# A change to a kernel

A Trainium2 kernel in Tile. Each change is traced through the code before it is run; then its result is given, and at the end why.

## The inputs

From the reference program:

~~~python
kernel_name = 'mk_seq_postln_d1_jaxref_r8_8416f4'
_drawn_inputs = setup_inputs
def setup_inputs(seed: int=0):
    np.random.seed(seed)
    _w = jnp.asarray
    def _L0_attn_setup():
        import jax, jax.numpy as jnp
        import numpy as np
        INFTY_APPROX = 1e+30
        ROTARY_BASE = 10000.0
        D_HEAD = 128
        def rope(x, base=ROTARY_BASE):
            *_, length, width = x.shape
            half = width // 2
            positions = jnp.arange(length)[:, None].astype(jnp.float32)
            ang_freqs = jnp.power(base, -jnp.arange(half) / half)[None, :]
            radians = positions * ang_freqs
            cos = jnp.cos(radians).astype(x.dtype)[None, None]
            sin = jnp.sin(radians).astype(x.dtype)[None, None]
            even, odd = jnp.split(x, 2, axis=-1)
            return jnp.concatenate([even * cos - odd * sin, even * sin + odd * cos], axis=-1)
        key = jax.random.key(seed)
        ks = jax.random.split(key, 5)
        B, T, M, H, D = (2, 256, 128, 8, D_HEAD)
        x = jax.random.normal(ks[0], (B, T, M), dtype=jnp.float32)
        scale = M ** (-0.5)
        wq = jax.random.normal(ks[1], (M, H, D), dtype=jnp.float32) * scale
        wk = jax.random.normal(ks[2], (M, H, D), dtype=jnp.float32) * scale
        wv = jax.random.normal(ks[3], (M, H, D), dtype=jnp.float32) * scale
        wo = jax.random.normal(ks[4], (H, D, M), dtype=jnp.float32) * scale
        return {'x': x, 'wq': wq, 'wk': wk, 'wv': wv, 'wo': wo}
    _L0_attn_in = _L0_attn_setup()
    def _L0_ffn_setup():
        import jax, jax.numpy as jnp
        import numpy as np
        EPS = 1e-12
        def rms_norm(t, gamma):
            n = jnp.maximum(jnp.linalg.norm(t, axis=-1, keepdims=True), EPS)
            scale = jnp.sqrt(jnp.asarray(t.shape[-1], t.dtype))
            return t / n * scale * gamma
        key = jax.random.key(seed)
        ks = jax.random.split(key, 4)
        b, s, d = (4, 512, 128)
        e, t = (8, 64)
        hidden = 4 * d
        return {'x': jax.random.normal(ks[0], (b, s, d), dtype=jnp.float32), 'gamma_x': jnp.ones((d,), dtype=jnp.float32), 'gamma_slot': jnp.ones((d,), dtype=jnp.float32), 'slot_embeds': jax.random.normal(ks[1], (e, t, d), dtype=jnp.float32), 'w1': jax.random.normal(ks[2], (d, hidden), dtype=jnp.float32) * (1.0 / np.sqrt(d)), 'w2': jax.random.normal(ks[3], (hidden, d), dtype=jnp.float32) * (1.0 / np.sqrt(hidden))}
    _L0_ffn_in = _L0_ffn_setup()
    _d = {'L0_attn_x': _L0_attn_in['x'], 'L0_attn_wq': _L0_attn_in['wq'], 'L0_attn_wk': _L0_attn_in['wk'], 'L0_attn_wv': _L0_attn_in['wv'], 'L0_attn_wo': _L0_attn_in['wo'], 'L0_ffn_gamma_x': _L0_ffn_in['gamma_x'], 'L0_ffn_gamma_slot': _L0_ffn_in['gamma_slot'], 'L0_ffn_slot_embeds': _L0_ffn_in['slot_embeds'], 'L0_ffn_w1': _L0_ffn_in['w1'], 'L0_ffn_w2': _L0_ffn_in['w2']}
    _x0 = _d['L0_attn_x']
    _d['L0_attn_x'] = jax.random.normal(jax.random.fold_in(jax.random.key(seed), 1), (8, 1024, 128), dtype=_x0.dtype)
    del _x0
    return _d
def setup_inputs(seed=0):
    import zlib
    import numpy as np
    out = dict(_drawn_inputs(seed))
    spreads = {'L0_ffn_gamma_x': (1.0, 0.2), 'L0_ffn_gamma_slot': (1.0, 0.2)}
    factors = {}
    for name, (base, spread) in spreads.items():
        noise = np.random.default_rng([zlib.crc32(name.encode()), seed]).standard_normal(out[name].shape)
        drawn = base * np.exp(spread * noise) if base else spread * noise
        out[name] = jnp.asarray(drawn.astype(out[name].dtype))
    for name, factor in factors.items():
        out[name] = (out[name] * factor).astype(out[name].dtype)
    return out
~~~

## The kernel

This version passes the check below. Lines that stand in the diff are not repeated here, as marked.

~~~python
from contextlib import ExitStack
import numpy as np
import concourse.bass as bass
import concourse.tile as tile
from concourse import mybir
from concourse._compat import with_exitstack
F32 = mybir.dt.float32
F32R = mybir.dt.float32r
BF16 = mybir.dt.bfloat16
AF = mybir.ActivationFunctionType
ALU = mybir.AluOpType
AX = mybir.AxisListType
B, T, M, H = 8, 1024, 128, 8
NB = T // 128
E, ET = 8, 64
HID = 512
@with_exitstack
def attn_ffn_kernel(ctx, tc, x, wq, wk, wv, wo, gamma_x, gamma_slot, slot_embeds, w1, w2,
                    cosd, sind, identd, maskd, out):
    nc = tc.nc
# ... lines 21 to 27 stand in the diff
    def mm(o, a, b, start, stop=False):
        PE.matmul(o, a, b, start=start, stop=stop, skip_group_check=True)
    def mm3(o, a, b, start, stop):
# ... lines 31 to 38 stand in the diff
        S.copy(hi, src)
        V.tensor_tensor(lo, src, f(hi), ALU.subtract)
    def split_p(src, hi, lo):
        S.copy(hi, src)
        G.tensor_tensor(lo, src, f(hi), ALU.subtract)
    ident = const([128, 128], F32, "ident")
    nc.sync.dma_start(ident, identd)
    identb = const([128, 128], BF16, "identb")
    maskb = const([128, 128], BF16, "maskb")
    V.tensor_copy(identb, ident)
    cos2 = const([128, T], F32, "cos2")
    sin2 = const([128, T], F32, "sin2")
    w1h, w1l = const([128, HID], F32R, "w1h"), const([128, HID], F32R, "w1l")
    w2h, w2l = const([128, 4, 128], F32R, "w2h"), const([128, 4, 128], F32R, "w2l")
    seh, sel = const([128, E * ET], F32R, "seh"), const([128, E * ET], F32R, "sel")
    wqk = [(const([128, H * 128], F32R, n + "h"), const([128, H * 128], F32R, n + "l")) for n in ("wq", "wk")]
    Wh, Wl = const([128, H * 128], F32R, "Wh"), const([128, H * 128], F32R, "Wl")
    mhalf = const([128, NB], F32, "mhalf")
# ... lines 57 to 66 stand in the diff
        return t
    xT = {}
    x0 = load_x(0)
    for i, (wsrc, scale) in enumerate(((wq, 1.0 / 128.0), (wk, None))):
        t = wp.tile([128, 2, T], F32, name=f"wload{i}", tag="rot" if i == 0 else "t2")
        t = t[:, 0, :]
        nc.sync.dma_start(t, wsrc.rearrange("m h d -> m (h d)"))
        if scale is not None:
            V.tensor_scalar(t, t, scale, None, ALU.mult)
        split_v(t, wqk[i][0], wqk[i][1])
    nc.sync.dma_start(cos2, cosd)
# ... lines 78 to 84 stand in the diff
        wot = wt[:, 2:4, :].rearrange("p a (b c) -> p (a b) c", c=128)
        wvT = fbuf("wvT")[:, 0:2, :].rearrange("p a c -> p (a c)")
        nc.scalar.dma_start(wvt, wv.rearrange("m h d -> m (h d)"))
        nc.scalar.dma_start(wot, wo.rearrange("h d m -> d h m"))
        for g in range(2):
            p = misc()
            for i in range(4):
                h = 4 * g + i
                PE.transpose(p[:, i * 128:(i + 1) * 128], wvt[:, h * 128:(h + 1) * 128], ident)
            V.tensor_copy(wvT[:, g * 512:(g + 1) * 512], p)
        for g in range(2):
            p = misc()
            for i in range(4):
                h = 4 * g + i
                mm(p[:, i * 128:(i + 1) * 128], wvT[:, h * 128:(h + 1) * 128], wot[:, h, :], i == 0, i == 3)
            split_v(p, Wh[:, g * 512:(g + 1) * 512], Wl[:, g * 512:(g + 1) * 512])
    def setup_ffn():
        fb = fbuf("fset")
        t = fb[:, 0, :]
        nc.sync.dma_start(t, w1)
        split_p(t, w1h, w1l)
        t = fb[:, 1, :].rearrange("p (n c) -> p n c", n=4)
        nc.sync.dma_start(t, w2.rearrange("(n p) d -> p n d", p=128))
        split_p(t, w2h, w2l)
        nc.sync.dma_start(gx, gamma_x.rearrange("(d o) -> d o", o=1))
        nc.sync.dma_start(gs, gamma_slot.rearrange("(d o) -> d o", o=1))
# ... lines 111 to 117 stand in the diff
        G.tensor_tensor(ss[:, 0:4], ss[:, 0:4], mhalf[:, 0:4], ALU.pow)
        for i in range(4):
            V.tensor_scalar(sq[:, i, :], se[:, i, :], ss[:, i:i + 1], None, ALU.mult)
# ... lines 121 to 127 stand in the diff
        split_p(s2, seh, sel)
# ... lines 129 to 148 stand in the diff
        hl = []
        def pe(g, st):
            if not hl:
                hl.append(wp.tile([128, T], F32R, name=f"xTh{b}", tag="xTh", bufs=1))
                hl.append(wp.tile([128, T], F32R, name=f"xTl{b}", tag="xTl", bufs=1))
                xT[b] = hl
            st.append(misc())
            for i in range(4):
                PE.transpose(st[0][:, i * 128:(i + 1) * 128], src()[:, 4 * g + i, :], ident)
        for g in range(2):
            st = []
            cs = slice(g * 512, (g + 1) * 512)
            at(t + g, lambda g=g, st=st: pe(g, st))
            at(t + g + 0.8, lambda cs=cs, st=st: S.copy(hl[0][:, cs], st[0]))
            at(t + g + 1.6, lambda cs=cs, st=st: V.tensor_tensor(hl[1][:, cs], st[0], f(hl[0])[:, cs], ALU.subtract))
    def proj(t0, t1, t2_, t3, b, h):
        hs = slice(h * 128, (h + 1) * 128)
        rt = []
        def pe(i, g, st):
            wh, wl = wqk[i]
            cs = slice(g * 512, (g + 1) * 512)
            st.append(misc())
            mm3(st[0], (wh[:, hs], wl[:, hs]), (xT[b][0][:, cs], xT[b][1][:, cs]), True, True)
        def rot(i, g, st):
            if not rt:
                rt.append(wp.tile([128, 2, T], F32, name=f"rot{b}_{h}", tag="rot", bufs=1))
                rt.append(wp.tile([128, 2, T], F32, name=f"t2{b}_{h}", tag="t2", bufs=1))
            cs = slice(g * 512, (g + 1) * 512)
            V.tensor_tensor(rt[0][:, i, cs], st[0], cos2[:, cs], ALU.mult)
            V.tensor_tensor(rt[1][:, i, cs], st[0], sin2[:, cs], ALU.mult)
        def dma():
            G.dma_start(rt[0][0:64], rt[1][64:128], accum_op=ALU.add)
            G.dma_start(rt[0][64:128], rt[1][0:64], accum_op=ALU.add)
        def shi(i, g):
            if (b, h) not in qk:
                qk[b, h] = (wp.tile([128, 2, T], F32R, name=f"qkh{b}_{h}", tag="qkh", bufs=2),
                            wp.tile([128, 2, T], F32R, name=f"qkl{b}_{h}", tag="qkl", bufs=2))
            cs = slice(g * 512, (g + 1) * 512)
            S.copy(qk[b, h][0][:, i, cs], rt[0][:, i, cs])
        def slo(i, g):
            hi, lo = qk[b, h]
            cs = slice(g * 512, (g + 1) * 512)
            G.tensor_tensor(lo[:, i, cs], rt[0][:, i, cs], f(hi)[:, i, cs], ALU.subtract)
        for n, (g, i) in enumerate(((0, 0), (0, 1), (1, 0), (1, 1))):
            st = []
            t = t0 + n * (t1 - t0) / 4
            at(t, lambda i=i, g=g, st=st: pe(i, g, st))
            at(t + 0.9, lambda i=i, g=g, st=st: rot(i, g, st))
            if n == 3:
                at(t + 2.4, dma)
            t = t2_ + n * (t3 - t2_) / 4
            at(t, lambda i=i, g=g: shi(i, g))
            at(t + 0.8, lambda i=i, g=g: slo(i, g))
    def uproj(t, b, h, g):
        cs = slice(h * 128, (h + 2) * 128)
        st = []
        def pe():
            st.append(misc())
            for i in range(2):
                js = slice((2 * g + i) * 128, (2 * g + i + 1) * 128)
                o = st[0][:, i * 256:(i + 1) * 256]
                mm(o, xT[b][0][:, js], Wh[:, cs], i == 0)
                mm(o, xT[b][0][:, js], Wl[:, cs], False)
                mm(o, xT[b][1][:, js], Wh[:, cs], False, True)
        def hi():
# ... lines 214 to 219 stand in the diff
        at(t, pe)
        at(t + 0.9, hi)
        at(t + 1.7, lo)
    def srows(t0, t1, b, h, c):
        k = 1 + c
        def row(i, t, dt):
            ib = 4 * c + i
            n = (ib + 1) * 128
            hn = n // k
            qs = slice(ib * 128, (ib + 1) * 128)
            w = max(hn, 256)
            p = []
            s = {}
            def pe(g):
                hi, lo = qk[b, h]
                p.append(misc())
                o = p[g][:, 0:w]
                ks = slice(g * hn, g * hn + w)
                mm(o, hi[:, 0, qs], hi[:, 1, ks], True)
                mm(o, hi[:, 0, qs], lo[:, 1, ks], False)
                mm(o, lo[:, 0, qs], hi[:, 1, ks], False, g < k - 1)
                if g == k - 1:
                    mm(p[g][:, hn - 128:hn], identb, maskb, False, True)
            def mx(g):
                if g == 0:
                    s["nm"] = wp.tile([128, 3], F32, name=f"nm{b}_{h}_{ib}", tag="nm", bufs=4)
                    s["l"] = wp.tile([128, 4], F32, name=f"l{b}_{h}_{ib}", tag="l", bufs=4)
                V.tensor_reduce(s["nm"][:, g:g + 1], p[g][:, 0:hn], AX.X, ALU.max, negate=True)
                if g == 1:
                    V.tensor_tensor(s["nm"][:, 2:3], s["nm"][:, 0:1], s["nm"][:, 1:2], ALU.min)
            def ex(g):
                if g == 0:
                    Pt[b, h, ib] = wp.tile([128, n], F32, name=f"P{b}_{h}_{ib}", tag=f"P{ib}", bufs=1)
                m = s["nm"][:, 2 * c:2 * c + 1]
                S.activation(Pt[b, h, ib][:, g * hn:(g + 1) * hn], p[g][:, 0:hn], AF.Exp, bias=m,
                             scale=1.0, accum_out=s["l"][:, g:g + 1])
            def rc():
                l = s["l"]
                if c:
                    V.tensor_tensor(l[:, 2:3], l[:, 0:1], l[:, 1:2], ALU.add)
                V.reciprocal(l[:, 3:4], l[:, 2 * c:2 * c + 1])
            def nrm():
                P = Pt[b, h, ib]
                G.tensor_scalar(P, P, s["l"][:, 3:4], 1.0, ALU.mult, ALU.mult)
            for g in range(k):
                at(t + g * dt / k, lambda g=g: pe(g))
                at(t + g * dt / k + 1.0, lambda g=g: mx(g))
            te = t + (k - 1) * dt / k + 1.9
            for g in range(k):
                at(te + 0.7 * g, lambda g=g: ex(g))
            te += 0.7 * k
            at(te + 0.4, rc)
            at(te + 0.8, nrm)
        wts = [max(2 * (4 * c + i + 1), 3) for i in range(4)]
        tot = float(sum(wts))
        t = t0
        for i in range(4):
# ... lines 277 to 290 stand in the diff
                c0 = 128 * i0
            s = {}
            def pe():
                s["p"] = misc()
                for slot, ib, j in blocks:
# ... lines 296 to 328 stand in the diff
            at(t + AVLAG, pm2)
# ... lines 330 to 571 stand in the diff
    prep_x(-30, 0, lambda: xs[0])
    proj(-28.0, -20.0, -16.0, -8.0, 0, 0)
    at(-20.0, setup_W)
    at(-5.0, setup_ffn)
    seq = [(b, h) for b in range(B) for h in range(H)]
    for n, (b, h) in enumerate(seq):
        t = n * TP
        if h == H - 3 and b + 1 < B:
            at(t, lambda b=b: xload(b + 1))
        if h == H - 2 and b + 1 < B:
            prep_x(t + 0.70 * TP, b + 1, lambda b=b: xs[b + 1])
        if n + 1 < len(seq):
            proj(t, t + 0.58 * TP, t + 0.64 * TP, t + 0.96 * TP, *seq[n + 1])
        if h % 2 == 0:
            for g, o in enumerate((0.27, 0.42, 0.55, 0.62)):
                uproj(t + o * TP, b, h, g)
        srows(t, t + 0.48 * TP, b, h, 0)
        srows(t + 0.5 * TP, t + 0.98 * TP, b, h, 1)
# ... lines 590 to 596 stand in the diff
        'L0_ffn_gamma_slot', 'L0_ffn_slot_embeds', 'L0_ffn_w1', 'L0_ffn_w2']
def _consts():
    f = np.arange(64, dtype=np.float32)
    freq = np.power(np.float32(10000.0), -f / np.float32(64)).astype(np.float32)
    rad = np.arange(T, dtype=np.float32)[None, :] * freq[:, None]
    c, s = np.cos(rad).astype(np.float32), np.sin(rad).astype(np.float32)
    cos2 = np.concatenate([c, c], 0)
    sin2 = np.concatenate([s, -s], 0)
    ident = np.eye(128, dtype=np.float32)
    i = np.arange(128)
    mask = np.where(i[None, :] > i[:, None], np.float32(-1e30), np.float32(0)).astype(mybir.dt.np(BF16))
    return {"cos2": cos2, "sin2": sin2, "identity": ident, "mask": mask}
def kernel(**inputs):
    import concourse.bacc as _bacc
    from concourse.bass_utils import run_bass_kernel_spmd as _run
    nc = _bacc.Bacc("TRN2", target_bir_lowering=False, num_devices=1)
    arrays, args = {}, []
    for name in _INS:
        a = np.ascontiguousarray(inputs[name])
        arrays[f"in_{name}"] = a
        args.append(nc.dram_tensor(f"in_{name}", a.shape, mybir.dt.from_np(a.dtype), kind="ExternalInput").ap())
    for name, a in _consts().items():
        a = np.ascontiguousarray(a)
        arrays[f"c_{name}"] = a
        args.append(nc.dram_tensor(f"c_{name}", a.shape, mybir.dt.from_np(a.dtype), kind="ExternalInput").ap())
    args.append(nc.dram_tensor("out_0", (B, T, M), F32, kind="ExternalOutput").ap())
    with tile.TileContext(nc, schedule_with_timeline_sim=True) as tc:
        attn_ffn_kernel(tc, *args)
    r = _run(nc, [arrays], core_ids=[0])
    return r.results[0]["out_0"]
~~~

## The check

Each version is built for the chip and then run in the instruction-level simulator with its race detector on. The run must end, and the outputs must be finite and agree with the reference within bounds. A version can fail by a data race, a semaphore race, a deadlock, NaN or inf, wrong values, a read of memory that it has not written, or a refusal by the build. The simulator fills memory that was never written with NaN and refuses most reads of bytes that still belong to an earlier tile. Tile gives a tile its slot at its first write; tiles of one tag take their slots in the order in which the code first writes them, while other ready work may be reordered; a deadlock over slots is found when the kernel is built. The race detector takes semaphore waits and drains, with what follows from them, as order. Queue order serves between TensorE's matmuls and transposes, except in the row-tile case below; on another engine it does not order a compute instruction's write after an earlier compute instruction's read, whatever the distance. It also counts as data races, when nothing orders them, two engines on one PSUM bank and 32-partition quadrant, reads included; two matmuls from different row tiles of one tiling mode into one bank and quadrant; and two Pool instructions in which different Q7 cores both read or both write the same 16 partitions, the cores being counted from each operand's start partition. A wait on an engine's compute instruction covers its earlier compute instructions. Most reads of SBUF or PSUM bytes last written under another tensor's name are refused, padding included.

## Change 1, to the kernel above

~~~diff
--- before.py
+++ after.py
@@ -21,7 +21,7 @@
     V, S, G, PE = nc.vector, nc.scalar, nc.gpsimd, nc.tensor
     cp = ctx.enter_context(tc.tile_pool(name="cp", bufs=1))
     wp = ctx.enter_context(tc.tile_pool(name="wp", bufs=1))
-    pm = ctx.enter_context(tc.tile_pool(name="pm", bufs=5, space=bass.MemoryType.PSUM))
+    pm = ctx.enter_context(tc.tile_pool(name="pm", bufs=6, space=bass.MemoryType.PSUM))
     ps = ctx.enter_context(tc.tile_pool(name="ps", bufs=1, space=bass.MemoryType.PSUM))
     def const(shape, dt, name):
         return cp.tile(shape, dt, name=name, tag=name)
@@ -31,8 +31,8 @@
         mm(o, a[0], b[0], start)
         mm(o, a[0], b[1], False)
         mm(o, a[1], b[0], False, stop)
-    def misc(dt=F32, name="pm"):
-        return pm.tile([128, 512], dt, name=name, tag="pm")
+    def misc(name="pm"):
+        return pm.tile([128, 512], F32, name=name, tag="pm")
     def f(t):
         return t.bitcast(F32)
     def split_v(src, hi, lo):
@@ -57,10 +57,8 @@
     G.memset(mhalf, -0.5)
     gx = const([128, 1], F32, "gx")
     gs = const([128, 1], F32, "gs")
-    t2h = [const([128, 512], F32R, f"t2h{i}") for i in range(2)]
-    t2l = [const([128, 512], F32R, f"t2l{i}") for i in range(2)]
-    for t in t2h + t2l:
-        V.memset(f(t)[:, 0:128], 0.0)
+    ones = const([128, 128], F32, "ones")
+    V.memset(ones, 1.0)
     def load_x(b):
         t = wp.tile([128, NB, 128], F32, name=f"x{b}", tag="x", bufs=1)
         nc.sync.dma_start(t, x[b].rearrange("(n p) d -> p n d", p=128))
@@ -78,7 +76,7 @@
     nc.sync.dma_start(sin2, sind)
     nc.sync.dma_start(maskb, maskd)
     def fbuf(name):
-        return wp.tile([128, 4, 512], F32, name=name, tag="fb", bufs=2)
+        return wp.tile([128, 4, 512], F32, name=name, tag="Ls", bufs=2)
     def setup_W():
         wt = fbuf("wt")
         wvt = wt[:, 0:2, :].rearrange("p a c -> p (a c)")
@@ -111,7 +109,7 @@
         se = fb[:, 2, :].rearrange("p (n c) -> p n c", n=4)
         nc.sync.dma_start(se, slot_embeds.rearrange("e t d -> (e t) d").rearrange("(n p) d -> p n d", p=128))
         sq = fb[:, 3, :].rearrange("p (n c) -> p n c", n=4)
-        ss = wp.tile([128, NB], F32, name="ss", tag="rs", bufs=2)
+        ss = wp.tile([128, NB], F32, name="ss", tag="ssw", bufs=1)
         V.tensor_tensor(sq, se, se, ALU.mult)
         V.tensor_reduce(ss[:, 0:4], sq, AX.X, ALU.add)
         V.tensor_scalar(ss[:, 0:4], ss[:, 0:4], 1e-24, 1.0 / 128.0, ALU.max, ALU.mult)
@@ -121,7 +119,7 @@
         p = misc()
         for i in range(4):
             PE.transpose(p[:, i * 128:(i + 1) * 128], sq[:, i, :], ident)
-        gg = wp.tile([128, 1], F32, name="gg", tag="nM", bufs=4)
+        gg = wp.tile([128, 1], F32, name="gg", tag="ssw2", bufs=1)
         V.tensor_tensor(gg, gx, gs, ALU.mult)
         s2 = fb[:, 2, :]
         V.tensor_scalar(s2, p, gg, None, ALU.mult)
@@ -129,20 +127,9 @@
     plan = []
     def at(t, fn):
         plan.append((t, len(plan), fn))
-    def combine(l, nm, n, key):
-        m = wp.tile([128, n], F32, name=f"cm{key}", tag="cm", bufs=2)
-        V.tensor_reduce(m, nm, AX.X, ALU.min)
-        e = wp.tile([128, n, 2], F32, name=f"ce{key}", tag="ce", bufs=2)
-        V.tensor_tensor(e, m[:, :, None].to_broadcast([128, n, 2]), nm, ALU.subtract)
-        S.activation(e, e, AF.Exp)
-        V.tensor_tensor(l, l, e, ALU.mult)
-        r = wp.tile([128, n], F32, name=f"cr{key}", tag="cr", bufs=2)
-        V.tensor_reduce(r, l, AX.X, ALU.add)
-        V.reciprocal(r, r)
-        V.tensor_tensor(e, e, r[:, :, None].to_broadcast([128, n, 2]), ALU.mult)
-        return e
     qk = {}
     u = {}
+    uf = {}
     Pt = {}
     Ot = {}
     def prep_x(t, b, src):
@@ -214,6 +201,9 @@
             u[b, h, g] = (wp.tile([128, 2, 256], F32R, name=f"uh{b}_{h}_{g}", tag=f"uh{g}", bufs=1),
                           wp.tile([128, 2, 256], F32R, name=f"ul{b}_{h}_{g}", tag=f"ul{g}", bufs=1))
             S.copy(u[b, h, g][0], st[0].rearrange("p (a c) -> p a c", a=2))
+            if g % 2:
+                uf[b, h, g] = wp.tile([128, 256], F32, name=f"uf{b}_{h}_{g}", tag=f"uf{g}", bufs=1)
+                S.copy(uf[b, h, g], st[0][:, 256:512])
         def lo():
             uh, ul = u[b, h, g]
             V.tensor_tensor(ul, st[0].rearrange("p (a c) -> p a c", a=2), f(uh), ALU.subtract)
@@ -277,14 +267,13 @@
             dt = (t1 - t0) * wts[i] / tot
             row(i, t, dt)
             t += dt
-    ctr = [0]
     def av(t0, t1, b, h, c):
         last = h == H - 1
         def group(jb, t):
             t2 = jb == 4 * c + 2
             if t2:
                 blocks = [(1, 4 * c + 3, jb + 1), (2, jb, jb), (3, 4 * c + 3, jb)]
-                c0 = 128
+                c0 = 256
             else:
                 i0 = max(0, jb - 4 * c)
                 blocks = [(i, 4 * c + i, jb) for i in range(i0, 4)]
@@ -296,33 +285,27 @@
                     PE.transpose(s["p"][:, slot * 128:(slot + 1) * 128], Pt[b, h, ib][:, j * 128:(j + 1) * 128],
                                  ident)
             def hi():
+                s["h"] = wp.tile([128, 512], F32R, name=f"Th{b}_{h}_{jb}", tag="Th", bufs=TB)
+                s["l"] = wp.tile([128, 512], F32R, name=f"Tl{b}_{h}_{jb}", tag="Tl", bufs=TB)
+                S.copy(s["h"][:, c0:512], s["p"][:, c0:512])
                 if t2:
-                    i = ctr[0] % 2
-                    ctr[0] += 1
-                    s["h"], s["l"] = t2h[i], t2l[i]
-                else:
-                    s["h"] = wp.tile([128, 512], F32R, name=f"Th{b}_{h}_{jb}", tag="Th", bufs=3)
-                    s["l"] = wp.tile([128, 512], F32R, name=f"Tl{b}_{h}_{jb}", tag="Tl", bufs=3)
-                S.copy(s["h"][:, c0:512], s["p"][:, c0:512])
+                    s["f"] = wp.tile([128, 128], F32, name=f"Tf{b}_{h}_{jb}", tag="Tf", bufs=2)
+                    S.copy(s["f"], s["p"][:, 128:256])
             def lo():
                 V.tensor_tensor(s["l"][:, c0:512], s["p"][:, c0:512], f(s["h"])[:, c0:512], ALU.subtract)
-            def acc(j, o0, s0, n, stop):
-                uh, ul = u[b, h - h % 2, j // 2]
-                us = slice((h % 2) * 128, (h % 2) * 128 + 128)
-                uh, ul = uh[:, j % 2, us], ul[:, j % 2, us]
-                o = Ot[b, c][:, o0:o0 + n]
-                ph, pl = s["h"], s["l"]
-                mm(o, uh, ph[:, s0:s0 + n], h == 0 and j == 0)
-                mm(o, ul, ph[:, s0:s0 + n], False)
-                mm(o, uh, pl[:, s0:s0 + n], False, stop)
             def pm2():
                 if (b, c) not in Ot:
                     Ot[b, c] = ps.tile([128, 512], F32, name=f"O{b}_{c}", tag=f"O{c}", bufs=1)
+                uh, ul = u[b, h - h % 2, jb // 2]
+                us = slice((h % 2) * 128, (h % 2) * 128 + 128)
+                uh, ul = uh[:, jb % 2, us], ul[:, jb % 2, us]
+                o = Ot[b, c][:, c0:512]
+                ph, pl = s["h"][:, c0:512], s["l"][:, c0:512]
+                mm(o, uh, ph, h == 0 and jb == 0)
+                mm(o, ul, ph, False)
+                mm(o, uh, pl, False)
                 if t2:
-                    acc(jb, 256, 256, 256, False)
-                    acc(jb + 1, 256, 0, 256, last)
-                else:
-                    acc(jb, c0, c0, 512 - c0, False)
+                    mm(Ot[b, c][:, 384:512], uf[b, h - h % 2, (jb + 1) // 2][:, us], s["f"], False, last)
             at(t, pe)
             at(t + 0.8, hi)
             at(t + 1.6, lo)
@@ -330,242 +313,261 @@
         n = 4 * c + 3
         for jb in range(n):
             group(jb, t0 + (t1 - t0) * jb / n)
-    def layernorm_stats(t, y, r):
-        def stats(i):
-            if i == 0:
-                r["st"] = wp.tile([128, NB, 6], F32, name="st", tag="st", bufs=2)
-                r["mv"] = wp.tile([128, NB, 2], F32, name="mv", tag="mv", bufs=2)
-            V.bn_stats(r["st"][:, i, :], y()[:, i, :])
-            V.bn_aggr(r["mv"][:, i, :], r["st"][:, i, :])
-        def add():
-            r["rs"] = wp.tile([128, NB], F32, name="rs", tag="rs", bufs=2)
-            V.tensor_scalar(r["rs"], r["mv"][:, :, 1], 1e-5, None, ALU.add)
-        for i in range(NB):
-            at(t + 0.6 * i, lambda i=i: stats(i))
-        t += 0.6 * NB
-        at(t + 0.4, add)
-        at(t + 0.8, lambda: G.tensor_tensor(r["rs"], r["rs"], mhalf, ALU.pow))
-        return t + 2.0
-    def add_T(t, src, c, res, dst):
-        st = []
-        def pe():
-            st.append(misc())
-            for i in range(4):
-                PE.transpose(st[0][:, i * 128:(i + 1) * 128], src()[:, i * 128:(i + 1) * 128], ident)
-        at(t, pe)
-        at(t + 0.9, lambda: V.tensor_tensor(dst()[:, 4 * c:4 * c + 4, :],
-                                            st[0].rearrange("p (a c) -> p a c", a=4),
-                                            res()[:, 4 * c:4 * c + 4, :], ALU.add))
-    def ffn(b, tO0, tO1, dt):
+    def ffn(b, tO, dt, alt=False, tmid=None):
         r = {}
-        def y():
-            return r["y"]
+        def tl(key, shape, dtype, tag, bufs=1, atag=None, abufs=1):
+            if alt and atag:
+                tag, bufs = atag, abufs
+            r[key] = wp.tile(shape, dtype, name=f"f{b}_{key}", tag=tag, bufs=bufs)
+            return r[key]
         def evac(c):
             if c == 0:
                 r["xr"] = load_x(b)
-                r["y"] = wp.tile([128, NB, 128], F32, name=f"y{b}", tag="y", bufs=1)
-            r["os"] = wp.tile([128, 512], F32, name=f"os{b}_{c}", tag="os", bufs=1)
-            S.copy(r["os"], Ot[b, c])
-        for c, t in ((0, tO0), (1, tO1)):
-            at(t, lambda c=c: evac(c))
-            add_T(t + 0.9, lambda: r["os"], c, lambda: r["xr"], y)
-        t = layernorm_stats(tO1 + 2.5, y, r)
-        def fz0():
-            r["fz"] = fz = wp.tile([128, NB], F32, name=f"fz{b}", tag="fz", bufs=2)
-            V.tensor_tensor(fz, r["rs"], r["rs"], ALU.mult)
-            V.tensor_tensor(fz, fz, r["mv"][:, :, 1], ALU.mult)
+                tl("y", [128, NB, 128], F32, "y", 1, "rot", 1)
+            tl(f"os{c}", [128, 512], F32, "os", OSB)
+            S.copy(r[f"os{c}"], Ot[b, c])
+        def tpe(key, src):
+            r[key] = misc()
+            for i in range(4):
+                PE.transpose(r[key][:, i * 128:(i + 1) * 128], r[src][:, i * 128:(i + 1) * 128], ident)
+        def tadd(key, c, res):
+            cs = slice(4 * c, 4 * c + 4)
+            V.tensor_tensor(r["y"][:, cs, :], r[key].rearrange("p (a c) -> p a c", a=4), r[res][:, cs, :], ALU.add)
+        def stats(c, i):
+            if i == 0:
+                tl(f"st{c}", [128, 4, 6], F32, "st", 2)
+                tl(f"mv{c}", [128, 4, 2], F32, "mv", 4)
+            V.bn_stats(r[f"st{c}"][:, i, :], r["y"][:, 4 * c + i, :])
+            V.bn_aggr(r[f"mv{c}"][:, i, :], r[f"st{c}"][:, i, :])
+        def addeps(c):
+            tl(f"rs{c}", [128, 4], F32, "rs", 4)
+            V.tensor_scalar(r[f"rs{c}"], r[f"mv{c}"][:, :, 1], 1e-5, None, ALU.add)
+        def rstd(c):
+            G.tensor_tensor(r[f"rs{c}"], r[f"rs{c}"], mhalf[:, 0:4], ALU.pow)
+        def apply(c, i):
+            yi = r["y"][:, 4 * c + i, :]
+            V.tensor_scalar(yi, yi, r[f"mv{c}"][:, i, 0:1], r[f"rs{c}"][:, i:i + 1], ALU.subtract, ALU.mult)
+        def norm_t(t, c):
+            for i in range(4):
+                at(t + 0.6 * i, lambda i=i: stats(c, i))
+            at(t + 2.6, lambda: addeps(c))
+            at(t + 3.0, lambda: rstd(c))
+            return t + 4.4
+        def fz0(c):
+            fz = tl(f"fz{c}", [128, 4], F32, "fz", 4)
+            V.tensor_tensor(fz, r[f"rs{c}"], r[f"rs{c}"], ALU.mult)
+            V.tensor_tensor(fz, fz, r[f"mv{c}"][:, :, 1], ALU.mult)
             V.tensor_scalar(fz, fz, 1e-24 / 128.0, None, ALU.max)
-        def x1(i):
-            V.tensor_scalar(r["y"][:, i, :], r["y"][:, i, :], r["mv"][:, i, 0:1], r["rs"][:, i:i + 1],
-                            ALU.subtract, ALU.mult)
-        at(t, fz0)
-        at(t + 0.6, lambda: G.tensor_tensor(r["fz"], r["fz"], mhalf, ALU.pow))
-        for i in range(NB):
-            at(t + 0.7 + 0.3 * i, lambda i=i: x1(i))
-        t += 3.5
+        def fz1(c):
+            G.tensor_tensor(r[f"fz{c}"], r[f"fz{c}"], mhalf[:, 0:4], ALU.pow)
         def zv(c):
             if c == 0:
-                for n in ("zh", "zl"):
-                    r[n] = wp.tile([128, NB, 128], F32R, name=f"{n}{b}", tag=n, bufs=1)
-                for n in ("zTh", "zTl"):
-                    r[n] = wp.tile([128, T], F32R, name=f"{n}{b}", tag=n, bufs=1)
-            r["z", c] = wp.tile([128, 4, 128], F32, name=f"z{b}_{c}", tag="os", bufs=1)
+                tl("zh", [128, NB, 128], F32R, "zh", 1, "t2", 1)
+                tl("zl", [128, NB, 128], F32R, "zl", 1, "xTh", 1)
+            tl(f"z{c}", [128, 4, 128], F32, "os", OSB)
             for j in range(4):
-                i = 4 * c + j
-                V.tensor_scalar(r["z", c][:, j, :], r["y"][:, i, :], r["fz"][:, i:i + 1], None, ALU.mult)
+                V.tensor_scalar(r[f"z{c}"][:, j, :], r["y"][:, 4 * c + j, :], r[f"fz{c}"][:, j:j + 1], None, ALU.mult)
         def zpe(c):
-            r["zp", c] = misc()
+            r[f"zp{c}"] = misc()
             for j in range(4):
-                PE.transpose(r["zp", c][:, j * 128:(j + 1) * 128], r["z", c][:, j, :], ident)
+                PE.transpose(r[f"zp{c}"][:, j * 128:(j + 1) * 128], r[f"z{c}"][:, j, :], ident)
+        def hi(key, src, tag="f"):
+            tl("h" + key, [128, 512], F32R, tag + "h", 2 if tag == "f" else TB, "Th", TB)
+            tl("l" + key, [128, 512], F32R, tag + "l", 2 if tag == "f" else TB, "Tl", TB)
+            S.copy(r["h" + key], src)
+        def lo(key, src, eng):
+            eng.tensor_tensor(r["l" + key], src, f(r["h" + key]), ALU.subtract)
+        def pair(key):
+            return r["h" + key], r["l" + key]
         def zhi(c):
-            S.copy(r["zh"][:, 4 * c:4 * c + 4, :], r["z", c])
-            S.copy(r["zTh"][:, c * 512:(c + 1) * 512], r["zp", c])
+            S.copy(r["zh"][:, 4 * c:4 * c + 4, :], r[f"z{c}"])
+            hi(f"z{c}", r[f"zp{c}"])
         def zlo(c):
-            sl, cs = slice(4 * c, 4 * c + 4), slice(c * 512, (c + 1) * 512)
-            G.tensor_tensor(r["zl"][:, sl, :], r["z", c], f(r["zh"])[:, sl, :], ALU.subtract)
-            V.tensor_tensor(r["zTl"][:, cs], r["zp", c], f(r["zTh"])[:, cs], ALU.subtract)
+            sl = slice(4 * c, 4 * c + 4)
+            G.tensor_tensor(r["zl"][:, sl, :], r[f"z{c}"], f(r["zh"])[:, sl, :], ALU.subtract)
+            lo(f"z{c}", r[f"zp{c}"], V)
+        def lpe(i):
+            r[f"L{i}"] = misc()
+            zh, zl = pair(f"z{i // 4}")
+            ss = slice((i % 4) * 128, (i % 4 + 1) * 128)
+            mm3(r[f"L{i}"], (zh[:, ss], zl[:, ss]), (seh, sel), True, True)
+        def lcp(i):
+            if i % 4 == 0:
+                tl(f"Ls{i // 4}", [128, 4, 512], F32, "Ls", 2, "qkh", 2)
+            S.copy(r[f"Ls{i // 4}"][:, i % 4, :], r[f"L{i}"])
+        def Ls(i):
+            return r[f"Ls{i // 4}"][:, i % 4, :]
+        def lmx(i):
+            if i == 0:
+                tl("nM", [128, NB, 3], F32, "nM", 2)
+            V.tensor_reduce(r["nM"][:, i, 0:1], r[f"L{i}"], AX.X, ALU.max, negate=True)
+            if i == 1:
+                tl("R", [128, 512], F32, "R", 1, "xTl", 1)
+                V.tensor_tensor(r["R"], r["L1"], Ls(0), ALU.max)
+            elif i:
+                V.tensor_tensor(r["R"], r[f"L{i}"], r["R"], ALU.max)
         for c in range(2):
+            t = tO[c]
+            at(t, lambda c=c: evac(c))
+            at(t + 0.9, lambda c=c: tpe(f"ot{c}", f"os{c}"))
+            at(t + 1.8, lambda c=c: tadd(f"ot{c}", c, "xr"))
+            t = norm_t(t + 2.6, c)
+            at(t, lambda c=c: fz0(c))
+            at(t + 0.5, lambda c=c: fz1(c))
+            for i in range(4):
+                at(t + 0.6 + 0.25 * i, lambda c=c, i=i: apply(c, i))
+            t += 2.4
+            if c == 1 and tmid is not None:
+                t = max(t, tmid)
             at(t, lambda c=c: zv(c))
             at(t + 1.0, lambda c=c: zpe(c))
             at(t + 1.8, lambda c=c: zhi(c))
-            at(t + 3.0, lambda c=c: zlo(c))
-            t += 4.5
-        def lpe(n, c):
-            ns, cs = slice(n * 128, (n + 1) * 128), slice(c * 512, (c + 1) * 512)
-            r["L", c] = misc()
-            mm3(r["L", c], (seh[:, ns], sel[:, ns]), (r["zTh"][:, cs], r["zTl"][:, cs]), True, True)
-        def lmx(n, c):
-            if (n, c) == (0, 0):
-                r["ld"] = wp.tile([128, 4, 2], F32, name=f"ld{b}", tag="ld", bufs=2)
-                r["nd"] = wp.tile([128, 4, 2], F32, name=f"nd{b}", tag="nd", bufs=2)
-            V.tensor_reduce(r["nd"][:, n, c:c + 1], r["L", c], AX.X, ALU.max, negate=True)
-        def lex(n, c):
-            if n % 2 == 0 and c == 0:
-                r["D", n // 2] = fbuf(f"D{b}_{n}")
-            S.activation(r["D", n // 2][:, 2 * (n % 2) + c, :], r["L", c], AF.Exp, bias=r["nd"][:, n, c:c + 1],
-                         scale=1.0, accum_out=r["ld"][:, n, c:c + 1])
-        def lnorm(n):
-            for c in range(2):
-                d = r["D", n // 2][:, 2 * (n % 2) + c, :]
-                G.tensor_scalar(d, d, r["ef"][:, n, c:c + 1], 1.0, ALU.mult, ALU.mult)
-        for n in range(4):
-            for c in range(2):
-                at(t, lambda n=n, c=c: lpe(n, c))
-                at(t + 1.1, lambda n=n, c=c: lmx(n, c))
-                at(t + 2.0, lambda n=n, c=c: lex(n, c))
+            at(t + 2.8, lambda c=c: zlo(c))
+            t += 4.4
+            for i in range(4 * c, 4 * c + 4):
+                at(t, lambda i=i: lpe(i))
+                at(t + 1.0, lambda i=i: lcp(i))
+                at(t + 1.7, lambda i=i: lmx(i))
                 t += dt
-        t += 3.0
-        def comb():
-            r["ef"] = combine(r["ld"], r["nd"], 4, f"f{b}")
-        at(t, comb)
-        t += 2.5
-        for n in range(4):
-            at(t + 0.9 * n, lambda n=n: lnorm(n))
-        t += 4.5
-        def dpe(i):
-            r["dp", i] = misc()
-            for n in range(4):
-                d = r["D", n // 2][:, 2 * (n % 2) + i // 4, (i % 4) * 128:(i % 4 + 1) * 128]
-                PE.transpose(r["dp", i][:, n * 128:(n + 1) * 128], d, ident)
-        def hi(key, src, tag="f"):
-            r["h", key] = wp.tile([128, 512], F32R, name=f"h{b}_{key}", tag=tag + "h", bufs=2 if tag == "f" else 3)
-            r["l", key] = wp.tile([128, 512], F32R, name=f"l{b}_{key}", tag=tag + "l", bufs=2 if tag == "f" else 3)
-            S.copy(r["h", key], src)
-        def lo(key, src, eng):
-            eng.tensor_tensor(r["l", key], src, f(r["h", key]), ALU.subtract)
+        t += 2.0
+        def rmax():
+            tl("mc", [128, 4], F32, "mc", 2)
+            V.tensor_reduce(r["mc"], r["rt"].rearrange("p (a c) -> p a c", a=4), AX.X, ALU.max)
+        def mbpe():
+            r["mb"] = misc()
+            for k in range(4):
+                mm(r["mb"][:, k * 128:(k + 1) * 128], r["mc"][:, k:k + 1].to_broadcast([128, 128]), ident,
+                   k == 0, k == 3)
+        def mbcp():
+            tl("MB", [128, 512], F32, "MB", 1, "xTl", 1)
+            S.copy(r["MB"], r["mb"])
+        at(t, lambda: tpe("rt", "R"))
+        at(t + 0.9, rmax)
+        at(t + 1.8, mbpe)
+        at(t + 3.0, mbcp)
+        t += 3.8
+        def D(i):
+            return r["ft"][:, i % 4, :]
+        def dsub(i):
+            if i == 0:
+                tl("ft", [128, 4, 512], F32, "ft", 1, "qkl", 2)
+            V.tensor_tensor(D(i), Ls(i), r["MB"], ALU.subtract)
+        def dex(i):
+            S.activation(D(i), D(i), AF.Exp)
+        def dsum(i):
+            if i == 1:
+                G.tensor_tensor(r["R"], D(0), D(1), ALU.add)
+            elif i:
+                G.tensor_tensor(r["R"], r["R"], D(i), ALU.add)
         def spe(i):
             if i == 0:
-                r["acc"] = pm.tile([128, 512], F32, name=f"slp{b}", tag="acc", bufs=1)
-            mm3(r["acc"], (r["zh"][:, i, :], r["zl"][:, i, :]), (r["h", f"d{i}"], r["l", f"d{i}"]), i == 0, i == NB - 1)
+                r["acc"] = misc(name="slp")
+            mm3(r["acc"], (r["zh"][:, i, :], r["zl"][:, i, :]), pair(f"d{i}"), i == 0, i == NB - 1)
         for i in range(NB):
-            at(t, lambda i=i: dpe(i))
-            at(t + 0.9, lambda i=i: hi(f"d{i}", r["dp", i]))
-            at(t + 1.8, lambda i=i: lo(f"d{i}", r["dp", i], V))
-            at(t + 3.2, lambda i=i: spe(i))
+            at(t, lambda i=i: dsub(i))
+            at(t + 0.8, lambda i=i: dex(i))
+            at(t + 1.6, lambda i=i: hi(f"d{i}", D(i)))
+            at(t + 2.4, lambda i=i: lo(f"d{i}", D(i), G))
+            at(t + 3.8, lambda i=i: dsum(i))
+            at(t + 4.4, lambda i=i: spe(i))
             t += dt
-        t += 3.0
-        def sl():
-            r["sh"] = wp.tile([128, 512], F32R, name=f"slh{b}", tag="fh", bufs=2)
-            r["sl"] = wp.tile([128, 512], F32R, name=f"sll{b}", tag="fl", bufs=2)
-            S.activation(r["sh"], r["acc"], AF.Copy, scale=gx)
-        at(t, sl)
-        at(t + 0.9, lambda: V.scalar_tensor_tensor(r["sl"], r["acc"], gx, f(r["sh"]), ALU.mult, ALU.subtract))
-        t += 2.2
+        t += 4.5
+        def cspe():
+            r["cs"] = misc()
+            mm(r["cs"], ones, r["R"], True, True)
+        def scs():
+            tl("sl", [128, 512], F32, "os", OSB)
+            V.tensor_copy(r["MB"], r["cs"])
+            V.scalar_tensor_tensor(r["sl"], r["acc"], gx, r["MB"], ALU.mult, ALU.divide)
+        at(t, cspe)
+        at(t + 1.4, scs)
+        at(t + 2.8, lambda: hi("s", r["sl"]))
+        at(t + 3.7, lambda: lo("s", r["sl"], V))
+        t += 4.8
         def hpe(k):
             ks = slice(k * 128, (k + 1) * 128)
-            r["hp", k] = misc()
-            mm3(r["hp", k], (w1h[:, ks], w1l[:, ks]), (r["sh"], r["sl"]), True, True)
+            r[f"hp{k}"] = misc()
+            mm3(r[f"hp{k}"], (w1h[:, ks], w1l[:, ks]), pair("s"), True, True)
         def hcp(k):
             if k == 0:
-                r["hs"] = fbuf(f"hp{b}")
-            S.copy(r["hs"][:, k, :], r["hp", k])
+                tl("hid", [128, 4, 512], F32, "ft", 1, "qkl", 2)
+            S.copy(r["hid"][:, k, :], r[f"hp{k}"])
         for k in range(4):
             at(t, lambda k=k: hpe(k))
             at(t + 1.1, lambda k=k: hcp(k))
             t += dt
         t += 1.5
-        at(t, lambda: S.activation(r["hs"], r["hs"], AF.Gelu))
-        t += 5.5
+        at(t, lambda: S.activation(r["hid"], r["hid"], AF.Gelu))
+        t += 5.0
         def ppe(k):
             if k == 0:
-                r["acc"] = pm.tile([128, 512], F32, name=f"pp{b}", tag="acc", bufs=1)
-            mm3(r["acc"], (w2h[:, k, :], w2l[:, k, :]), (r["h", f"g{k}"], r["l", f"g{k}"]), k == 0, k == 3)
+                r["acc"] = misc(name="pp")
+            mm3(r["acc"], (w2h[:, k, :], w2l[:, k, :]), pair(f"g{k}"), k == 0, k == 3)
         for k in range(4):
-            at(t, lambda k=k: hi(f"g{k}", r["hs"][:, k, :]))
-            at(t + 0.9, lambda k=k: lo(f"g{k}", r["hs"][:, k, :], G))
+            at(t, lambda k=k: hi(f"g{k}", r["hid"][:, k, :]))
+            at(t + 0.9, lambda k=k: lo(f"g{k}", r["hid"][:, k, :], G))
             at(t + 2.8, lambda k=k: ppe(k))
             t += dt
         t += 2.5
         def pcp():
-            r["pt"] = wp.tile([128, 512], F32, name=f"pt{b}", tag="os", bufs=1)
+            tl("pt", [128, 512], F32, "os", OSB)
             S.copy(r["pt"], r["acc"])
-        def ptr():
-            r["pp"] = misc()
-            for k in range(4):
-                PE.transpose(r["pp"][:, k * 128:(k + 1) * 128], r["pt"][:, k * 128:(k + 1) * 128], ident)
         at(t, pcp)
-        at(t + 0.9, ptr)
+        at(t + 0.9, lambda: tpe("pp", "pt"))
         at(t + 1.8, lambda: hi("pr", r["pp"]))
         at(t + 2.7, lambda: lo("pr", r["pp"], V))
         t += 1.0
-        def cpe(i):
-            r["C"] = misc()
-            r["C", i] = r["C"]
-            ss = slice(i * 128, (i + 1) * 128)
-            mm3(r["C", i], (r["zTh"][:, ss], r["zTl"][:, ss]), (seh, sel), True, True)
-        def cmx(i):
-            r["nM", i] = wp.tile([128, 3], F32, name=f"nN{b}_{i}", tag="nM", bufs=4)
-            V.tensor_reduce(r["nM", i][:, 0:1], r["C", i], AX.X, ALU.max, negate=True)
         def cex(i):
-            if i % 4 == 0:
-                r["Ec", i // 4] = fbuf(f"Ec{b}_{i}")
-            S.activation(r["Ec", i // 4][:, i % 4, :], r["C", i], AF.Exp, bias=r["nM", i][:, 0:1], scale=1.0,
-                         accum_out=r["nM", i][:, 1:2])
+            S.activation(Ls(i), Ls(i), AF.Exp, bias=r["nM"][:, i, 0:1], scale=1.0, accum_out=r["nM"][:, i, 1:2])
         def crc(i):
-            V.reciprocal(r["nM", i][:, 2:3], r["nM", i][:, 1:2])
+            V.reciprocal(r["nM"][:, i, 2:3], r["nM"][:, i, 1:2])
         def cnr(i):
-            e = r["Ec", i // 4][:, i % 4, :]
-            G.tensor_scalar(e, e, r["nM", i][:, 2:3], 1.0, ALU.mult, ALU.mult)
+            G.tensor_scalar(Ls(i), Ls(i), r["nM"][:, i, 2:3], 1.0, ALU.mult, ALU.mult)
         def etr(c, n):
-            r["ep", n] = misc()
-            for i in range(4):
-                PE.transpose(r["ep", n][:, i * 128:(i + 1) * 128], r["Ec", c][:, i, n * 128:(n + 1) * 128], ident)
+            r[f"ep{n}"] = misc()
+            for i in range(4):
+                PE.transpose(r[f"ep{n}"][:, i * 128:(i + 1) * 128], Ls(4 * c + i)[:, n * 128:(n + 1) * 128], ident)
         def epe(c, n):
             if n == 0:
-                r["acc"] = pm.tile([128, 512], F32, name=f"po{b}_{c}", tag="acc", bufs=1)
+                r["acc"] = misc(name="po")
             ns = slice(n * 128, (n + 1) * 128)
-            mm3(r["acc"], (r["h", "pr"][:, ns], r["l", "pr"][:, ns]), (r["h", f"e{n}"], r["l", f"e{n}"]),
-                n == 0, n == 3)
-        def ocp():
-            r["os"] = wp.tile([128, 512], F32, name=f"of{b}", tag="os", bufs=1)
-            S.copy(r["os"], r["acc"])
+            ph, pl = pair("pr")
+            mm3(r["acc"], (ph[:, ns], pl[:, ns]), pair(f"e{n}"), n == 0, n == 3)
+        def ocp(c):
+            tl(f"of{c}", [128, 512], F32, "os", OSB)
+            S.copy(r[f"of{c}"], r["acc"])
+        def store(c):
+            cs = slice(4 * c, 4 * c + 4)
+            nc.sync.dma_start(out[b].rearrange("(n p) d -> p n d", p=128)[:, cs, :], r["y"][:, cs, :])
         for c in range(2):
             for j in range(4):
                 i = 4 * c + j
-                at(t, lambda i=i: cpe(i))
-                at(t + 1.1, lambda i=i: cmx(i))
-                at(t + 2.0, lambda i=i: cex(i))
-                at(t + 3.0, lambda i=i: crc(i))
-                at(t + 3.4, lambda i=i: cnr(i))
-                t += dt
-            te = t + 2.5
+                at(t, lambda i=i: cex(i))
+                at(t + 1.0, lambda i=i: crc(i))
+                at(t + 1.4, lambda i=i: cnr(i))
+                t += 0.6 * dt
+            te = t + 2.0
             for n in range(4):
                 at(te, lambda c=c, n=n: etr(c, n))
-                at(te + 0.9, lambda n=n: hi(f"e{n}", r["ep", n], "T"))
-                at(te + 1.8, lambda n=n: lo(f"e{n}", r["ep", n], V))
+                at(te + 0.9, lambda n=n: hi(f"e{n}", r[f"ep{n}"], "T"))
+                at(te + 1.8, lambda n=n: lo(f"e{n}", r[f"ep{n}"], V))
                 at(te + 3.2, lambda c=c, n=n: epe(c, n))
                 te += dt
             te += 3.0
-            at(te, ocp)
-            add_T(te + 0.9, lambda: r["os"], c, y, y)
-        t = layernorm_stats(te + 2.5, y, r)
-        for i in range(NB):
-            at(t + 0.3 * i, lambda i=i: x1(i))
-        at(t + 2.4, lambda: nc.sync.dma_start(out[b].rearrange("(n p) d -> p n d", p=128), r["y"]))
-        return t + 3.0
+            at(te, lambda c=c: ocp(c))
+            at(te + 0.9, lambda c=c: tpe(f"ot{c}", f"of{c}"))
+            at(te + 1.8, lambda c=c: tadd(f"ot{c}", c, "y"))
+            tn = norm_t(te + 2.6, c)
+            for i in range(4):
+                at(tn + 0.25 * i, lambda c=c, i=i: apply(c, i))
+            at(tn + 1.6, lambda c=c: store(c))
+            t = max(t, te - 2 * dt)
+        return tn
     TP = 27.0
     AVLAG = 3.2
-    FDT = 2.6
+    FDT = 3.2
+    TB = 3
+    OSB = 2
     xs = {0: x0}
     def xload(b):
         xs[b] = load_x(b)
@@ -590,7 +592,8 @@
         av(t + 0.62 * TP, t + 0.96 * TP, b, h, 0)
         av(t + 1.08 * TP, t + 1.56 * TP, b, h, 1)
         if h == H - 1:
-            ffn(b, t + 1.10 * TP, t + 1.58 * TP + 4.0, FDT if b + 1 < B else 1.6)
+            ffn(b, (t + 1.02 * TP, t + 1.58 * TP + 4.0), FDT if b + 1 < B else 1.6, b + 1 == B,
+                (len(seq) - 1.5) * TP if b + 2 == B else None)
     for _, _, fn in sorted(plan, key=lambda o: o[:2]):
         fn()
 _INS = ['L0_attn_x', 'L0_attn_wq', 'L0_attn_wk', 'L0_attn_wv', 'L0_attn_wo', 'L0_ffn_gamma_x',
~~~

### Trace

**Step 1. The hunks in order.**
- PSUM pool `pm` goes from 5 to 6 buffers. `misc` loses `dt`.
- `t2h`/`t2l` go, and `ones` [128,128] F32 comes with a memset.
- `fbuf` moves from tag `fb` to tag `Ls`, bufs 2.
- `ss` and `gg` move to tags `ssw` and `ssw2`.
- `combine` goes, and `uf` appears.
- `uproj.hi` also writes `uf` [128,256] F32 for odd `g`.
- `av`: `c0` is 256 for the last group, `Th`/`Tl` are always allocated, `Tf` is new, and the matmuls are inlined.
- `ffn` is rewritten around helper `tl` with alternative tags. Logits are computed once, as tokens by slots. A column max `R`, a broadcast `MB` and a column sum in `R` are new. The `acc` tag becomes `misc`.
- The constants `FDT`, `TB` and `OSB` change or appear. `ffn` is now called with `alt = (b + 1 == B)` and a `tmid` for b = 6.

**Step 2. PSUM banks.** Before: 5 `pm` + 1 `acc` + `O0` + `O1` = 8. After: 6 `pm` + `O0` + `O1` = 8. Each tile is [128,512] F32, 2 KiB, one bank. The sum fits exactly.

**Step 3. SBUF bytes per partition.** Usable is 224 − 16, about 208 KiB, or about 212,800 bytes.
- `cp`: ident 512, identb and maskb 512, cos2 and sin2 8192, w1/w2/se pairs 12288, wqk 16384, W pair 8192, ones 512, mhalf/gx/gs padded 96. Total 46688.
- `wp`, attention: x 4096, rot 8192, t2 8192, xTh and xTl 8192, qkh and qkl 32768, uh and ul 16384, uf1 and uf3 2048, P0..P7 18432, Th and Tl 12288, Tf 1024. Total 111616.
- `wp`, ffn: Ls 16384, ft 8192, y 4096, zh and zl 8192, os 4096, fh and fl 8192, R and MB 4096. Total 53248.
- Small tags: ssw and ssw2 64, nm 128, l 128, st 192, mv 128, rs 128, fz 128, nM 192, mc 64. Total 1152.

The sum is 212704, which leaves only about 100 bytes. The printed tags fit; a tag in an omitted line cannot be counted.

**Step 4. Attention tail.** Take c = 0, jb = 2. Blocks are (1, 3, 3), (2, 2, 2), (3, 3, 2). `S.copy(s["f"], s["p"][:, 128:256])` takes the transpose of row block 3, column block 3. The main matmuls cover columns 256:512 with `u` of block 2. The extra one writes `Ot[...][:, 384:512]` with `uf[..., (jb + 1) // 2]` = `uf[..., 1]`, which holds `st[0][:, 256:512]`, block 3 of two heads; `us` picks the head. Are both operands F32? `uf` and `Tf` are, so the dtypes match. Slot 0 of `p` is never written, and is anything reading it? `c0` = 256 and 128:256 leave it out. For c = 1, jb = 6 gives index 3, also odd. The pairing holds.

**Step 5. Accumulation bits.** First write to `Ot[b,c]`: h = 0, jb = 0, `start` true, columns 0:512 (c0 = 0), which clears the bank. Every later matmul adds. In `mbpe` only k = 0 starts; k = 1..3 find their bits clear and overwrite, as the Trainium skill's PSUM page describes. Its lhsT is `mc[:, k]` broadcast, so out[m,n] = mc[n,k], the slot maximum on every partition. The value is right.

**Step 6. Dispatch softmax.** `lmx(1)` forms max(L1, Ls(0)), where `Ls(0)` was written by `lcp(0)`. Trips 2..7 fold into `R`. `tpe("rt", "R")` transposes and `rmax` reduces over tokens. Then `D = exp(Ls - MB)`, `dsum(1)` overwrites `R` with D0 + D1, and trips 2..7 add. `cspe` with `ones` gives column sums, and `scs` divides. `D(i)` reuses `ft[:, i % 4]`; trip 4 writes over D(0) after its readers, which Tile orders. `scs` copies `cs` to `MB` before the divide, so its other operand from PSUM is only `acc`. The arithmetic is sound.

**Step 7. The accumulator inside the `pm` tag.** `po` is held from `epe(c,0)` to `ocp` while `etr` needs further `pm` tiles. Could six slots all be stuck? Slots come from a free pool. Score rows with k = 2 hold p[0] until p[1] exists, and transient tiles drain by themselves. With one accumulator held, five remain, the number the old kernel had. No cycle shows here.

**Step 8. Alternative tags for the last batch.** For b = 7, `alt` is true and `tl` replaces tag and bufs by `atag`, `abufs`. The map is y → rot (1), zh → t2 (1), zl → xTh (1), Ls0 and Ls1 → qkh (2), ft and hid → qkl (2), R → xTl (1), MB → xTl (1). The attention owners finish first: the last `proj` is issued at n = 62, and the last `uproj` at h = 6. Ls0 and Ls1 have two slots, and y, zh and zl stand alone.

`R` and `MB` share one tag with one buffer. Are their lifetimes disjoint?

- `R` gets the slot at `lmx(1)`: `tl("R", [128, 512], F32, "R", 1, "xTl", 1)`.
- `MB` wants it at `mbcp`: `tl("MB", [128, 512], F32, "MB", 1, "xTl", 1)`, then `S.copy(r["MB"], r["mb"])`.
- Is `R` dead after `tpe("rt", "R")`? No new tile is made for the sum: `G.tensor_tensor(r["R"], D(0), D(1), ALU.add)` writes the same tile, trips 2..7 read and write it, and `mm(r["cs"], ones, r["R"], True, True)` reads it last.

A tile's release depends on all of its accessors, so `R` is freed only after `cspe`. `cspe` needs `dsum(7)`, which needs `D(7)`; `dsub` computes that as `Ls(i) - r["MB"]`, and so waits for `mbcp`. `mbcp` needs the only `xTl` slot, still held by `R`. The cycle is mbcp → release of R → cspe → dsum → dsub → mbcp. No reordering breaks it, because each edge is a data or slot dependency.

**Step 9. Do batches 0..6 share it?** There `alt` is false, so the tags are `R` and `MB`, one slot each, and both tiles live together. Only b = 7 closes the cycle. The batch loop is fully unrolled Python, so the build meets it.

**Step 10. Remaining shared tags.** `os` with two buffers runs os0, os1, z0, z1, sl, pt, of0, of1. With b = 6 held back by `tmid` = 1687.5 and b = 7 starting near 1728.5, the two batches interleave on it, but each of those tiles has a short chain to its last reader. `ones` is memset before any use. Nothing earlier than the slot cycle is seen.

**Step 11. Weighing.** Space fits by only about 100 bytes, so a refusal for room is a lesser possibility. The `R`/`MB` cycle on `xTl` is certain on every schedule and is found while slots are assigned, before any simulation. The forecast is a deadlock reported by the build.

Verdict before the run: it deadlocks (chance of passing: 4 in 100).

### Result

The version deadlocked.

~~~text
DeadlockException: Deadlock detected!
Tile f7_MB_23736 (needed by I-23737, InstTensorCopy from kernel.py::443) is waiting for a slot of tag 'xTl' of pool 'wp' (bufs=1); all of that tag's slots are held by f7_R_23600.
If the tiles on a line above must be live at the same time, raise bufs= for their tag or give some of them another tag.
  line 626, in kernel: with tile.TileContext(nc, schedule_with_timeline_sim=True) as tc:
~~~

## Trying a fix

Step 8 found this cycle. The message names its two ends: `f7_MB_23736`, needed by I-23737, waits for the one slot of tag `xTl` in pool `wp`, held by `f7_R_23600`. `MB` needs its own slot; its ordinary tag `MB` already has one.

~~~diff
--- before.py
+++ after.py
@@ -440,5 +440,5 @@
                    k == 0, k == 3)
         def mbcp():
-            tl("MB", [128, 512], F32, "MB", 1, "xTl", 1)
+            tl("MB", [128, 512], F32, "MB", 1)
             S.copy(r["MB"], r["mb"])
         at(t, lambda: tpe("rt", "R"))
~~~

For b = 7, `R` keeps `xTl` and `MB` takes tag `MB`. Batch 6 writes its `MB` near 1709.7 and last reads it in `scs` near 1742; batch 7 writes its own near 1772.9, so the slot comes free without a cycle. No tag is added, so the total stays at 212704 bytes. The risk is a hidden fault in the tail: `Th` reaches all 3 slots where batches 6 and 7 interleave, and values were never compared. Chance of passing: 81 in 100.

The patched version was refused by the build.

~~~text
DOES NOT COMPILE: (TensorScalarPtr: I-3895)Source Kernel "kernel:"File "kernel.py",line 481 [INTERNAL_ERROR] [NCC_IXCG864] ISA check failed
 6# 0x0000564934A9859B in bin/walrus_driver
[cut]
~~~

### A second try, on top of the first

The run shows that the first fault is gone: slots are assigned and the build reaches code generation, where a fault that the deadlock hid shows. The message is cut, but names TensorScalarPtr I-3895 at line 481. Counting down from line 443, the `S.copy` into `MB`, line 481 is `V.scalar_tensor_tensor(r["sl"], r["acc"], gx, r["MB"], ALU.mult, ALU.divide)` in `scs`, a line of the change. The old form in `sl` had the same kinds of input, `acc` in PSUM, `gx` as pointer and an fp32 view in SBUF, with `ALU.mult, ALU.subtract`, and built. Its output was F32R, `sl` is F32; the other difference is `ALU.divide`, likely what the ISA check refuses. A repair must normalise without that operation. `V.reciprocal` of `cs` into `MB`, then `ALU.mult`, keeps the column sum. No other printed line divides.

~~~diff
--- before.py
+++ after.py
@@ -478,6 +478,6 @@
         def scs():
             tl("sl", [128, 512], F32, "os", OSB)
-            V.tensor_copy(r["MB"], r["cs"])
-            V.scalar_tensor_tensor(r["sl"], r["acc"], gx, r["MB"], ALU.mult, ALU.divide)
+            V.reciprocal(r["MB"], r["cs"])
+            V.scalar_tensor_tensor(r["sl"], r["acc"], gx, r["MB"], ALU.mult, ALU.mult)
         at(t, cspe)
         at(t + 1.4, scs)
~~~

The reciprocal takes the copy's place, so tiles, slots and instruction count stay, and each instruction in `scs` still reads one tensor from PSUM. Every column holds its maximum, so its sum is near 1 or above and the reciprocal is finite; one more rounding is small. What remains is what no run has reached yet: another refused form, such as the broadcast `mc` operand in `mbpe`, a race, or values outside the bounds. Those weigh less than a clean pass. Chance of passing: 84 in 100.

The patched version passed the check.

The run confirms both mends together: tag `MB` has room for batch 7, and `sl` stayed F32, so its dtype was not what the ISA check refused. The patched version was not run on a chip. It cures the slot cycle and replaces the refused divide. It gives up only the borrowing of `xTl` by `MB` and the divide in `scs`. "No other printed line divides" holds for engine instructions; `_consts` divides on the host.

## Why change 1 failed

Tile frees a slot only after every access to its tile, so where two tiles share a tag with one buffer, no access to the tile that holds the slot may depend on the tile that waits for it. Here the sum in `R` depends on `MB`. Before the change neither `R` nor `MB` existed, and in the printed lines only the `xTl` tiles of `prep_x` used that tag.

The build showed a second fault. The operation pair of an instruction has to be one that the build's ISA check accepts. With `ALU.mult, ALU.divide` the `scalar_tensor_tensor` in `scs` was refused. With `ALU.mult, ALU.mult`, the same operands and the same F32 output, it built. The one other difference is that `V.reciprocal` fills `MB` in place of a copy. Before the change the scaled `acc` was only split, with `ALU.mult, ALU.subtract`, and nothing was divided there. Step 6 checked the arithmetic of the divide, not whether the build takes it.

On a chip. The build stops while the instructions are being ordered, so no program exists and nothing reaches a chip.

The trace in hindsight. The forecast was right, by the right cause. Step 8 decided it, with step 9 limiting it to b = 7. The trace did not foresee the second fault, the refused divide, which the deadlock hid.

Step 10 says that `os` "runs os0, os1, z0, z1". In the plan `z0` comes 2.6 + 4.4 + 2.4 = 9.4 after `os0`, and `os1` comes 0.56 × 27 + 4 = 19.12 after it, so the order is os0, z0, os1, z1. Step 8's map leaves out `hi`, which moves `fh` and `fl` to `Th` and `Tl`.

The space total of step 3 recounts to 212704, tags in left-out lines excluded. The patched version adds no tag, fits and does not deadlock, which settles the doubts about space, the six `pm` slots and the `os` sharing.

To carry over. When a change gives tiles an alternative tag on one branch only, list the tiles per tag on that branch. Check that, with all slots of a tag held, no tile waits for a slot whose release depends on that tile itself, counting later reuse of the holder such as a running sum. Check also that the build accepts each newly used operation.
